# A change to a kernel

A Trainium2 kernel in raw Bass. Each change is traced through the code before it is run; then its result is given, and at the end why.

## The inputs

The reference program's inputs, by name, type and shape:

~~~text
x: float32 [64, 32, 512]
cond_128: float32 [64, 128]
fside_S_0: float32 [32]
L0_cond_W0: float32 [128, 128]
L0_cond_b0: float32 [128]
L0_cond_W1: float32 [128, 128]
L0_cond_b1: float32 [128]
L0_cond_W2: float32 [128, 8]
L0_cond_b2: float32 [8]
L0_cond_weight: float32 [8, 32, 32, 1]
L0_cond_bias_k: float32 [8, 32]
L0_ffn_W_org: float32 [512, 512]
L0_ffn_lora_down: float32 [8, 512, 64]
L0_ffn_lora_up: float32 [8, 64, 512]
L0_ffn_lora_keys: float32 [8, 128]
L0_ffn_Wq: float32 [128, 512]
L1_cond_weight: float32 [32, 8, 9]
L1_cond_c_weight: float32 [32, 128]
L1_ffn_up: float32 [16, 32, 128]
L1_ffn_down: float32 [16, 128, 32]
L1_ffn_perm: int32 [512]
~~~

## The kernel

This version passes the check below. Parts that the changes do not touch are left out, as marked.

~~~python
from contextlib import ExitStack
import numpy as np
import concourse.bass as bass
from concourse import mybir
ALU = mybir.AluOpType
ACT = mybir.ActivationFunctionType
AX = mybir.AxisListType
F32 = mybir.dt.float32
F32R = mybir.dt.float32r
I32 = mybir.dt.int32
P = 128
B, C, L = 64, 32, 512
E, R, KD = 8, 64, 128
NK = 8
H, DH, MH = 16, 32, 128
TAPS, CG = 9, 8
PH = 4
M = L // PH
BG = P // C
NG = 2
NCH = B // (BG * NG)
TN = P * NG
CB = BG * NG
BANK = 512
TPB = BANK // TN
NL = (E * R // P) // TPB
HPB = BANK // TN
NB = H // HPB
HT = H * DH // P
HPT = P // DH
GR = 8
KR = GR // HPB
SCORE_SCALE = 1.0 / (C * float(KD) ** 0.5)
assert NG == 2 and NL == 2
TAPB = 3
PACK_A = dict(condT=B, W0=P, W1=P, W2=NK, b0=1, b1=1, ident=P)
PACK_B = dict(keysT=E, cwT=C, side=C, Wq=L, W3=TAPB * P, dn=H * DH)
def offsets(pack):
    at, out = 0, {}
    for name, n in pack.items():
        out[name] = (at, at + n)
        at += n
    return out, at
def adaln_ffn(nc, x, pack_a, pack_b, wK, bk, b2, Wt, down, up, upf, idx_gather, idx_scatter, out):
# ... lines 45 to 47 left out
    with ctx:
        def sb(name, shape, dt=F32):
            return ctx.enter_context(nc.sbuf_tensor(name, shape, dt))
        def sem(name):
            return ctx.enter_context(nc.semaphore(name))
        def bank(name):
            return ctx.enter_context(nc.psum_tensor(name, [P, BANK], F32))
        ps_a = [bank("ps_a0"), bank("ps_a1")]
        ps_b = [bank("ps_b0"), bank("ps_b1")]
# ... lines 57 to 61 left out
        def A(name):
            return pa[:, col_a[name][0]:col_a[name][1]]
        def Bp(name):
            return pb[:, col_b[name][0]:col_b[name][1]]
# ... lines 66 to 72 left out
        dw_h, dw_l = sb("dw_h", [P, PH, L], F32R), sb("dw_l", [P, PH, L], F32R)
# ... lines 74 to 83 left out
        ig = sb("ig", [P, H], I32)
        isc = sb("isc", [P, HT], I32)
        xs = sb("xs", [P, NG, L])
        yf = sb("yf", [P, 2, L])
        y_h, y_l = sb("y_h", [P, PH, TN], F32R), sb("y_l", [P, PH, TN], F32R)
        ysum = sb("ysum", [P, PH, CB])
        sc_st = sb("sc_st", [CB, 4])
# ... lines 91 to 96 left out
        x1 = sb("x1", [P, NG, L])
        x1p = sb("x1p", [P, CB, M + 2])
# ... lines 99 to 101 left out
        gat = sb("gat", [P, GR, TN], F32R)
        act = sb("act", [P, KR, BANK])
        oT = sb("oT", [P, 2, TN])
        ztab = nc.dram_tensor("ztab", (2 * L, TN), F32, kind="Internal").ap()
        s_pa, s_pb, s_wk, s_idx = sem("pack_a_in"), sem("pack_b_in"), sem("kernels_in"), sem("index_in")
        s_wd, s_ww, s_wu, s_wf = sem("down_in"), sem("worg_in"), sem("up_in"), sem("heads_up_in")
        s_one = sem("ones_set")
# ... lines 109 to 119 left out
        s_rp, s_rt = sem("route_product"), sem("route_set")
        s_hw, s_lw = sem("weights_high"), sem("weights_low")
        s_x = [sem(f"x_in{g}") for g in range(NG)]
        s_mix, s_yf, s_yh, s_yl, s_ys = sem("mixed"), sem("y_full"), sem("y_high"), sem("y_low"), sem("y_summed")
        s_sc, s_sm, s_se, s_sr = sem("scores"), sem("scores_max"), sem("scores_exp"), sem("scores_recip")
        s_cf, s_ct, s_cc = sem("coef_ready"), sem("coef_turned"), sem("coefT_copied")
        s_lo, s_hf, s_hh, s_hl = sem("lora_down"), sem("h_full"), sem("h_high"), sem("h_low")
        s_bu, s_x1 = sem("base_and_up"), sem("x1_ready")
        s_xp = [sem(f"x1_phases{g}") for g in range(NG)]
        s_cv, s_zf, s_zh, s_zl = sem("convolved"), sem("z_full"), sem("z_high"), sem("z_low")
# ... lines 130 to 132 left out
        s_g = [sem(f"gathered{s}") for s in range(GR)]
        s_up, s_ga, s_dn, s_oe = sem("heads_up"), sem("activated"), sem("heads_down"), sem("oT_copied")
        s_so = [sem(f"scattered{s}") for s in range(2)]
        s_ix = sem("index_stepped")
        def before(eng, s, value):
            if not isinstance(value, int) or value > 0:
                eng.wait_ge(s, value)
        block = ctx.enter_context(nc.Block())
        @block.sync
        def _(sp):
            def load_x(i, g):
                before(sp, s_x1, NG * (i - 1) + g + 1)
                sp.dma_start(xs[:, g, :], x[bass.ds((i * NG + g) * P, P), :]).then_inc(s_x[g], 16)
            def phases(i, g):
                sp.wait_ge(s_x1, NG * i + g + 1)
                before(sp, s_xt, NG * (i - 1) + g + 1)
                for b in range(BG):
                    sp.dma_start(x1p[:, BG * g + b, 1:1 + M],
                                 x1[C * b:C * b + C, g, :].rearrange("c (r m) -> c r m", r=PH)).then_inc(s_xp[g], 16)
            def store_z(j, g):
                if g == 0:
                    for s in range(GR):
                        before(sp, s_g[s], 16 * (H // GR) * j)
                cols = slice(P * g, P * g + P)
                sp.wait_ge(s_zh, NG * j + g + 1)
                sp.dma_start(ztab[0:L, cols].rearrange("(m r) t -> m r t", r=PH),
                             z_h[:, :, cols].bitcast(F32)).then_inc(s_zt[g], 16)
                sp.wait_ge(s_zl, NG * j + g + 1)
                sp.dma_start(ztab[L:2 * L, cols].rearrange("(m r) t -> m r t", r=PH),
                             z_l[:, :, cols].bitcast(F32)).then_inc(s_zt[g], 16)
                sp.wait_ge(s_xe, NG * j + g + 1)
                sp.dma_start(out[:, bass.ds(j * TN + P * g, P)].rearrange("(m r) t -> m r t", r=PH),
                             x1T[:, :, cols]).then_inc(s_xo[g], 16)
            def chunk(i, more=True):
                if not isinstance(i, int) or i > 0:
                    for g in range(NG):
                        store_z(i - 1, g)
                for g in range(NG):
                    phases(i, g)
                    if more:
                        load_x(i + 1, g)
            sp.dma_start(pa[:, :], pack_a).then_inc(s_pa, 16)
            sp.dma_start(wK_sb[:, :, :], wK).then_inc(s_wk, 16)
            for g in range(NG):
                load_x(0, g)
            sp.dma_start(stage_w[:, 0, :], down).then_inc(s_wd, 16)
            sp.dma_start(stage_w[:, 1, :], Wt).then_inc(s_ww, 16)
            sp.dma_start(pb[:, :], pack_b).then_inc(s_pb, 16)
            sp.wait_ge(s_lw, 1)
            sp.dma_start(stage_w[:, 0, :], up).then_inc(s_wu, 16)
            sp.wait_ge(s_lw, 2)
            for q in range(HPT):
                sp.dma_start(stage_w[DH * q:DH * q + DH, 1, :], upf).then_inc(s_wf, 16)
            sp.wait_ge(s_pz, 1)
            chunk(0)
            chunk(1)
            with sp.Fori(2, NCH - 1) as i:
                chunk(i)
            chunk(NCH - 1, more=False)
            for g in range(NG):
                store_z(NCH - 1, g)
            for g in range(NG):
                sp.wait_ge(s_xo[g], 16 * NCH)
            for s in range(2):
                sp.wait_ge(s_so[s], 16 * (HT // 2) * NCH)
        @block.gpsimd
        def _(pool):
            limit = pool.alloc_register("limit")
            def value(v):
                if isinstance(v, int):
                    return v
                pool.reg_mov(limit, v)
                return limit
            def gather(j, h):
                free = value(NB * j + (h - GR) // HPB + 1 if h >= GR else NB * (j - 1) + (h + H - GR) // HPB + 1)
                pool.wait_ge(s_ix, 3)
                before(pool, s_up, free)
                pool.indirect_dma_start(
                    out=gat[:, h % GR, :].bitcast(F32), out_offset=None, in_=ztab,
                    in_offset=bass.IndirectOffsetOnAxis(ap=ig[:, h:h + 1], axis=0),
                ).then_inc(s_g[h % GR], 16)
            def scatter(j, t):
                ready = value(HT * j + t + 1)
                pool.wait_ge(s_ix, 3)
                pool.wait_ge(s_oe, ready)
                pool.indirect_dma_start(
                    out=out.rearrange("l (c t) -> (l c) t", t=TN),
                    out_offset=bass.IndirectOffsetOnAxis(ap=isc[:, t:t + 1], axis=0),
                    in_=oT[:, t % 2, :], in_offset=None, compute_op=ALU.add,
                ).then_inc(s_so[t % 2], 16)
            def chunk(j):
                for g in range(NG):
                    pool.wait_ge(s_zt[g], 32 * (j + 1))
                for h in range(GR + HPT):
                    gather(j, h)
                if not isinstance(j, int) or j > 0:
                    done = value(16 * (HT // 2) * j)
                    pool.wait_ge(s_ix, 3)
                    for s in range(2):
                        pool.wait_ge(s_so[s], done)
                    pool.tensor_scalar(isc[:, :], isc[:, :], 1.0, None, ALU.add).then_inc(s_ix, 1)
                    pool.wait_ge(s_ix, j + 3)
                for g in range(NG):
                    pool.wait_ge(s_xo[g], 16 * (j + 1))
                scatter(j, 0)
                for h in range(GR + HPT, H):
                    gather(j, h)
                for t in range(1, HT):
                    scatter(j, t)
            pool.memset(mixer[:, :, :], 0.0).then_inc(s_mz, 1)
            pool.memset(x1p[:, :, :], 0.0).then_inc(s_pz, 1)
            pool.wait_ge(s_idx, 32)
            pool.wait_ge(s_mz, 1)
            pool.wait_ge(s_pz, 1)
            for n, q in enumerate((1, 3)):
                rows = slice(DH * q, DH * q + DH)
                pool.tensor_scalar(ig[rows, :], ig[rows, :], float(L), None, ALU.add).then_inc(s_ix, 1)
                pool.wait_ge(s_ix, n + 1)
            pool.tensor_scalar(isc[:, :], isc[:, :], float(NCH), None, ALU.mult).then_inc(s_ix, 1)
            pool.wait_ge(s_ix, 3)
            chunk(0)
            with pool.Fori(1, NCH) as j:
                chunk(j)
        @block.scalar
        def _(sc):
            def high(dst, src, s, value):
                sc.wait_ge(s, value)
                sc.copy(dst, src).then_inc(s_hw, 1)
            def y_high(i, g):
                before(sc, s_bu, NG * i)
                sc.wait_ge(s_yf, NG * i + g + 1)
                sc.copy(y_h[:, :, P * g:P * g + P],
                        yf[:, g, :].rearrange("p (r t) -> p r t", r=PH)).then_inc(s_yh, 1)
            def scores_exp(i):
                sc.wait_ge(s_sm, 2 * (i + 1))
                sc.activation(coef_e[:, :], ps_c[0:CB, 0:E], ACT.Exp, bias=sc_st[:, 1:2],
                              scale=SCORE_SCALE, accum_out=sc_st[:, 2:3]).then_inc(s_se, 1)
            def z_high(j, g):
                before(sc, s_zt[g], 32 * j)
                sc.wait_ge(s_zf, NG * j + g + 1)
                sc.copy(z_h[:, :, P * g:P * g + P].rearrange("p r (b o) -> p r b o", b=BG),
                        zf[:, g, :].rearrange("p (b r o) -> p r b o", b=BG, r=PH)).then_inc(s_zh, 1)
                before(sc, s_xo[g], 16 * j)
                sc.wait_ge(s_xt, NG * j + g + 1)
                sc.copy(x1T[:, :, P * g:P * g + P].rearrange("p r (b o) -> p r b o", b=BG),
                        ps_b[g][:, :].rearrange("p (b o r) -> p r b o", b=BG, r=PH)).then_inc(s_xe, 1)
            def h_high(i, n):
                before(sc, s_bu, NG * i)
                sc.wait_ge(s_hf, NL * i + n + 1)
                sc.copy(h_h[:, TPB * n:TPB * n + TPB, :], hf[:, n, :, :]).then_inc(s_hh, 1)
            def gelu(j, k):
                sc.wait_ge(s_up, NB * j + k + 1)
                if k >= KR:
                    sc.wait_ge(s_dn, HT * j + (k - KR) * HPB // HPT + 1)
                sc.activation(act[:, k % KR, :], ps_up[k % 2][:, :], ACT.Gelu).then_inc(s_ga, 1)
            def out_tile(j, t):
                sc.wait_ge(s_dn, HT * j + t + 1)
                before(sc, s_so[t % 2], 16 * ((HT // 2) * j + t // 2))
                sc.copy(oT[:, t % 2, :], ps_dn[:, 0:TN]).then_inc(s_oe, 1)
            def heads(j):
                for t in range(HT):
                    for k in range(HPT // HPB):
                        gelu(j, t * (HPT // HPB) + k)
                    if t:
                        out_tile(j, t - 1)
                out_tile(j, HT - 1)
            def chunk(i):
                for g in range(NG):
                    y_high(i, g)
                scores_exp(i)
                for g in range(NG):
                    z_high(i - 1, g)
                for n in range(NL):
                    h_high(i, n)
                heads(i - 1)
            sc.dma_start(bk_sb[:, :], bk).then_inc(s_wk, 16)
            sc.dma_start(b2_sb[:, :], b2).then_inc(s_wk, 16)
            sc.dma_start(ig[:, :], idx_gather).then_inc(s_idx, 16)
# ... lines 311 to 323 left out
            last.then_inc(s_mb, 1)
            for g in range(NG):
                y_high(0, g)
            high(Wt_h[:, :, :].rearrange("p r n -> p (r n)"), stage_w[:, 1, :], s_ww, 16)
            scores_exp(0)
            high(up_h[:, :, :].rearrange("p r n -> p (r n)"), stage_w[:, 0, :], s_wu, 16)
            for n in range(NL):
                h_high(0, n)
            high(upf_s[:, :, :].rearrange("p h m -> p (h m)"), stage_w[:, 1, :], s_wf, 16 * HPT)
            chunk(1)
            with sc.Fori(2, NCH) as i:
                chunk(i)
            for g in range(NG):
                z_high(NCH - 1, g)
            heads(NCH - 1)
        @block.vector
        def _(ve):
            def low(dst, src, high_part, n):
                ve.wait_ge(s_hw, n)
                ve.tensor_tensor(dst, src, high_part.bitcast(F32), ALU.subtract).then_inc(s_lw, 1)
            def y_full(i, g):
                ve.wait_ge(s_mix, NG * i + g + 1)
                bias = mix_bias[:, bass.ds(i * TN + P * g, P)].unsqueeze(1).broadcast_to([P, PH, P])
                ve.tensor_tensor(yf[:, g, :].rearrange("p (r t) -> p r t", r=PH),
                                 ps_a[g][:, :].rearrange("p (r t) -> p r t", r=PH), bias,
                                 ALU.add).then_inc(s_yf, 1)
                ve.wait_ge(s_yf, NG * i + g + 1)
                ve.tensor_reduce(ysum[:, :, BG * g:BG * g + BG],
                                 yf[:, g, :].rearrange("p (r b o) -> p r b o", r=PH, b=BG),
                                 AX.X, ALU.add).then_inc(s_ys, 1)
            def y_low(i, g):
                ve.wait_ge(s_yh, NG * i + g + 1)
                cols = slice(P * g, P * g + P)
                ve.tensor_tensor(y_l[:, :, cols], yf[:, g, :].rearrange("p (r t) -> p r t", r=PH),
                                 y_h[:, :, cols].bitcast(F32), ALU.subtract).then_inc(s_yl, 1)
            def scores_softmax(i):
                ve.wait_ge(s_sc, i + 1)
                ve.reduce_max(sc_st[:, 0:1], ps_c[0:CB, 0:E], AX.X).then_inc(s_sm, 1)
                ve.wait_ge(s_sm, 2 * i + 1)
                ve.tensor_scalar(sc_st[:, 1:2], sc_st[:, 0:1], -SCORE_SCALE, None, ALU.mult).then_inc(s_sm, 1)
                ve.wait_ge(s_se, i + 1)
                ve.reciprocal(sc_st[:, 3:4], sc_st[:, 2:3]).then_inc(s_sr, 1)
                ve.wait_ge(s_sr, i + 1)
                ve.tensor_scalar(coef_b[:, :, :], coef_e[:, :].unsqueeze(2).broadcast_to([CB, E, R]),
                                 sc_st[:, 3:4], None, ALU.mult).then_inc(s_cf, 1)
            def coef_turned(i):
                ve.wait_ge(s_ct, i + 1)
                ve.tensor_copy(coefT[:, :, :],
                               ps_c[:, P:P + PH * CB].rearrange("p (t b) -> p t b", t=PH)).then_inc(s_cc, 1)
            def z_full(j, g):
                ve.wait_ge(s_cv, NG * j + g + 1)
                bias = conv_bias[:, bass.ds(j * TN + P * g, P)].rearrange("p (b o) -> p b o", b=BG)
                ve.tensor_tensor(zf[:, g, :].rearrange("p (b r o) -> p b r o", b=BG, r=PH),
                                 ps_a[g][:, :].rearrange("p (b r o) -> p b r o", b=BG, r=PH),
                                 bias.unsqueeze(2).broadcast_to([P, BG, PH, C]), ALU.add).then_inc(s_zf, 1)
            def z_low(j, g):
                before(ve, s_zt[g], 32 * j)
                ve.wait_ge(s_zh, NG * j + g + 1)
                ve.tensor_tensor(z_l[:, :, P * g:P * g + P].rearrange("p r (b o) -> p r b o", b=BG),
                                 zf[:, g, :].rearrange("p (b r o) -> p r b o", b=BG, r=PH),
                                 z_h[:, :, P * g:P * g + P].bitcast(F32).rearrange("p r (b o) -> p r b o", b=BG),
                                 ALU.subtract).then_inc(s_zl, 1)
            def h_full(i, n):
                ve.wait_ge(s_lo, NL * i + n + 1)
                ve.wait_ge(s_cc, i + 1)
                by = coefT[:, TPB * n:TPB * n + TPB, :].unsqueeze(3).broadcast_to([P, TPB, CB, C])
                ve.tensor_tensor(hf[:, n, :, :].rearrange("p t (b o) -> p t b o", b=CB),
                                 ps_a[n][:, :].rearrange("p (t b o) -> p t b o", t=TPB, b=CB), by,
                                 ALU.mult).then_inc(s_hf, 1)
            def h_low(i, n):
                ve.wait_ge(s_hh, NL * i + n + 1)
                ve.tensor_tensor(h_l[:, TPB * n:TPB * n + TPB, :], hf[:, n, :, :],
                                 h_h[:, TPB * n:TPB * n + TPB, :].bitcast(F32), ALU.subtract).then_inc(s_hl, 1)
            def x1_sum(i, g):
                ve.wait_ge(s_bu, NG * i + g + 1)
                before(ve, s_xp[g], 16 * BG * i)
                ve.tensor_tensor(x1[:, g, :], ps_b[g][:, :], xs[:, g, :], ALU.add).then_inc(s_x1, 1)
            def chunk(i):
                for g in range(NG):
                    y_full(i, g)
                for g in range(NG):
                    y_low(i, g)
                scores_softmax(i)
                z_full(i - 1, 0)
                z_low(i - 1, 0)
                coef_turned(i)
                z_full(i - 1, 1)
                z_low(i - 1, 1)
                for n in range(NL):
                    h_full(i, n)
                    h_low(i, n)
                for g in range(NG):
                    x1_sum(i, g)
            ve.memset(ones[:, :], 1.0).then_inc(s_one, 1)
            ve.wait_ge(s_cp, 3)
            ve.wait_ge(s_wk, 48)
            ve.tensor_tensor(lg[:, :], ps_c[0:B, P:P + NK], b2_sb[:, :], ALU.add).then_inc(s_dv, 1)
            ve.wait_ge(s_dv, 1)
            ve.reduce_max(stat[:, 2:3], lg[:, :], AX.X).then_inc(s_dv, 1)
            ve.wait_ge(s_dv, 2)
            ve.tensor_scalar(stat[:, 0:1], stat[:, 2:3], -1.0, None, ALU.mult).then_inc(s_dv, 1)
            ve.wait_ge(s_ce, 1)
            ve.reciprocal(stat[:, 3:4], stat[:, 1:2]).then_inc(s_dv, 1)
# ... lines 427 to 461 left out
            ve.tensor_tensor(stage_o[:, :].rearrange("p (b o) -> p b o", b=B),
                             A("condT").unsqueeze(2).broadcast_to([P, B, C]),
                             Bp("cwT").unsqueeze(1).broadcast_to([P, B, C]), ALU.mult).then_inc(s_dv, 1)
            for g in range(NG):
                x1_sum(0, g)
            ve.wait_ge(s_bp, 2)
            for n, b in enumerate((*ps_up, ps_dn, ps_c)):
                last = ve.tensor_tensor(
# ... lines 470 to 474 left out
                upf_s[2 * DH:P, :, :].rearrange("p h m -> p (h m)"), 4)
            ve.wait_ge(s_cb, 1)
            chunk(1)
            with ve.Fori(2, NCH) as i:
                chunk(i)
            for g in range(NG):
                z_full(NCH - 1, g)
                z_low(NCH - 1, g)
        @block.tensor
        def _(pe):
            mm = pe.matmul
            def mix(i, g):
                pe.wait_ge(s_x[g], 16 * (i + 1))
                before(pe, s_hf, NL * (i - 1) + g + 1)
                for r in range(PH):
                    last = mm(ps_a[g][:, P * r:P * r + P], xs[:, g, P * r:P * r + P],
                              mixer[:, i * NG + g, :], start=True, stop=True)
                last.then_inc(s_mix, 1)
            def scores(i):
                pe.wait_ge(s_ys, NG * (i + 1))
                before(pe, s_cc, i)
                for r in range(PH):
                    last = mm(ps_c[0:CB, 0:E], ysum[:, r, :], route[:, r, :], start=r == 0, stop=r == PH - 1)
                last.then_inc(s_sc, 1)
            def turn_coef(i):
                pe.wait_ge(s_cf, i + 1)
                for t in range(PH):
                    last = mm(ps_c[:, P + CB * t:P + CB * t + CB], coef_b[:, 2 * t:2 * t + 2, :],
                              A("ident")[0:CB, 0:CB], start=True, stop=True)
                last.then_inc(s_ct, 1)
            def conv(j, g, last_chunk=False):
                pe.wait_ge(s_xp[g], 16 * BG * (j + 1))
                if last_chunk:
                    pe.wait_ge(s_hf, NL * j + g + 1)
                else:
                    pe.wait_ge(s_yf, NG * (j + 1) + g + 1)
                for b in range(BG):
                    for k in range(TAPB):
                        last = mm(ps_a[g][:, P * b:P * b + P], x1p[:, BG * g + b, k:k + M],
                                  Bp("W3")[:, P * k:P * k + P], start=k == 0, stop=k == TAPB - 1)
                last.then_inc(s_cv, 1)
                pe.wait_ge(s_x1, NG * j + g + 1)
                for b in range(BG):
                    last = pe.transpose(ps_b[g][:, P * b:P * b + P], x1p[:, BG * g + b, 1:1 + M], A("ident"))
                last.then_inc(s_xt, 1)
            def split_product(dst, lh, ll, rh, rl, start, stop):
                mm(dst, lh, rh, start=start, stop=False)
                mm(dst, lh, rl, start=False, stop=False)
                return mm(dst, ll, rh, start=False, stop=stop)
            def lora_down(i, n):
                if n == 0:
                    pe.wait_ge(s_yh, NG * (i + 1))
                    pe.wait_ge(s_yl, NG * (i + 1))
                if isinstance(i, int) and i == 0:
                    pe.wait_ge(s_yf, n + 1)
                else:
                    pe.wait_ge(s_zf, NG * (i - 1) + n + 1)
                for t in range(TPB):
                    w = slice(P * (TPB * n + t), P * (TPB * n + t) + P)
                    for r in range(PH):
                        last = split_product(ps_a[n][:, TN * t:TN * t + TN], dw_h[:, r, w], dw_l[:, r, w],
                                             y_h[:, r, :], y_l[:, r, :], r == 0, r == PH - 1)
                last.then_inc(s_lo, 1)
            def up_head(j, h):
                k = h // HPB
                pe.wait_ge(s_g[h % GR], 16 * ((H // GR) * j + h // GR + 1))
                if h % HPB == 0 and k >= 2:
                    pe.wait_ge(s_ga, NB * j + k - 1)
                at = TN * (h % HPB)
                last = mm(ps_up[k % 2][:, at:at + TN], upf_s[:, h, :], gat[:, h % GR, :], start=True, stop=True)
                if h % HPB == HPB - 1:
                    last.then_inc(s_up, 1)
            def down_heads(j, t):
                pe.wait_ge(s_ga, NB * j + (t + 1) * HPT // HPB)
                before(pe, s_oe, HT * j + t)
                for q in range(HPT):
                    h = HPT * t + q
                    at = TN * (h % HPB)
                    last = mm(ps_dn[DH * q:DH * q + DH, 0:TN], Bp("dn")[:, DH * h:DH * h + DH],
                              act[:, (h // HPB) % KR, at:at + TN], start=True, stop=True)
                last.then_inc(s_dn, 1)
            def base_up(i, g, j=None):
                if isinstance(i, int) and i == 0:
                    if g == 0:
                        pe.wait_ge(s_lw, 2)
                else:
                    pe.wait_ge(s_xe, NG * (i - 1) + g + 1)
                cols = slice(P * g, P * g + P)
                heads = iter(range(g * H // NG, (g + 1) * H // NG))
                for s in range(2 * PH):
                    r = s % PH
                    if s == PH and g == 0:
                        pe.wait_ge(s_hh, NL * (i + 1))
                        pe.wait_ge(s_hl, NL * (i + 1))
                        if isinstance(i, int) and i == 0:
                            pe.wait_ge(s_lw, 3)
                    src = (y_h, y_l, Wt_h, Wt_l) if s < PH else (h_h, h_l, up_h, up_l)
                    last = split_product(ps_b[g][:, :], src[0][:, r, cols], src[1][:, r, cols],
                                         src[2][:, r, :], src[3][:, r, :], s == 0, s == 2 * PH - 1)
                    if s == 2 * PH - 1:
                        last.then_inc(s_bu, 1)
                    if j is not None:
                        h = next(heads)
                        up_head(j, h)
                        if h % HPT == 1 and h // HPT > g * HT // NG:
                            down_heads(j, h // HPT - 1)
                if j is not None:
                    down_heads(j, (g + 1) * HT // NG - 1)
            def chunk(i):
                for g in range(NG):
                    mix(i, g)
                scores(i)
                conv(i - 1, 0)
                turn_coef(i)
                conv(i - 1, 1)
                for n in range(NL):
                    lora_down(i, n)
                for g in range(NG):
                    base_up(i, g, i - 1)
            pe.wait_ge(s_pa, 16)
            mm(ps_c[:, 0:B], A("W0"), A("condT"), start=True, stop=True).then_inc(s_cp, 1)
            pe.wait_ge(s_cg, 1)
            mm(ps_dn[:, 0:B], A("W1"), h1[:, :], start=True, stop=True).then_inc(s_cp, 1)
            pe.wait_ge(s_cg, 2)
            mm(ps_c[0:B, P:P + NK], h2[:, :], A("W2"), start=True, stop=True).then_inc(s_cp, 1)
            pe.wait_ge(s_dv, 5)
            pe.transpose(ps_dn[0:NK, P:P + B], lg[:, :], A("ident")[0:B, 0:B]).then_inc(s_cp, 1)
# ... lines 602 to 621 left out
            scores(0)
            pe.wait_ge(s_lw, 1)
            lora_down(0, 0)
            turn_coef(0)
            lora_down(0, 1)
            for g in range(NG):
                base_up(0, g)
            pe.wait_ge(s_dv, 8)
            pe.wait_ge(s_cc, 1)
            for n, b in enumerate((*ps_up, ps_dn, ps_c)):
                last = mm(b[:, :], ones[:, :], stage_o[:, BANK * n:BANK * n + BANK], start=True, stop=True)
            last.then_inc(s_bp, 1)
            pe.wait_ge(s_cb, 1)
            pe.wait_ge(s_lw, 4)
            chunk(1)
            with pe.Fori(2, NCH) as i:
                chunk(i)
            for g in range(NG):
                conv(NCH - 1, g, last_chunk=True)
            for h in range(H):
                up_head(NCH - 1, h)
                if h % HPT == 1 and h > HPT:
                    down_heads(NCH - 1, h // HPT - 1)
            down_heads(NCH - 1, HT - 1)
def phased(a, axis):
    a = np.moveaxis(a, axis, -1)
    a = a.reshape(*a.shape[:-1], M, PH).swapaxes(-1, -2).reshape(*a.shape[:-1], L)
    return np.moveaxis(a, -1, axis)
def conv_blocks(w):
    out = np.zeros((C, PH, TAPB, PH, C), w.dtype)
    for o in range(C):
        rows = slice(o // CG * CG, o // CG * CG + CG)
        for rp in range(PH):
            for k in range(TAPB):
                for r in range(PH):
                    tap = PH * k + rp - r
                    if 0 <= tap < TAPS:
                        out[rows, rp, k, r, o] = w[o, :, tap]
    return out.reshape(P, TAPB * P)
def by_partition(a):
    return a.reshape(-1, P, a.shape[1]).swapaxes(0, 1).reshape(P, -1)
def kernel(**inputs):
# ... lines 664 to 670 left out
    pack_b = [a["L0_ffn_lora_keys"].T, a["L1_cond_c_weight"].T, np.tile(a["fside_S_0"], (P, 1)),
              phased(a["L0_ffn_Wq"], 1), conv_blocks(a["L1_cond_weight"]),
              a["L1_ffn_down"].transpose(1, 0, 2).reshape(MH, H * DH)]
    arrays = {
# ... lines 675 to 677 left out
        "wK": np.tile(wk, (1, 1, BG, 1)).reshape(NK, C, P),
        "bk": a["L0_cond_bias_k"],
        "b2": np.tile(a["L0_cond_b2"], (B, 1)),
# ... lines 681 to 684 left out
        "idx_gather": np.tile(perm.reshape(H, DH).T, (HPT, 1)),
# ... lines 686 to 689 left out
    for name, v in arrays.items():
        v = feed[f"in_{name}"] = np.ascontiguousarray(v)
        args.append(nc.dram_tensor(f"in_{name}", v.shape, mybir.dt.from_np(v.dtype), kind="ExternalInput").ap())
    args.append(nc.dram_tensor("out_t", (L, B * C), F32, kind="ExternalOutput").ap())
# ... lines 694 to 697 left out
~~~

## The check

Each version is built for the chip and then run in the instruction-level simulator with its race detector on. The run must end, and the outputs must be finite and agree with the reference within bounds. A version can fail by a data race, a semaphore race, a deadlock, NaN or inf, wrong values, a read of memory that it has not written, or a refusal by the build. The simulator fills memory that was never written with NaN and refuses most reads of bytes that still belong to an earlier tile.

## Change 1, to the kernel above

~~~diff
--- before.py
+++ after.py
@@ -30,8 +30,9 @@
 HPT = P // DH
 GR = 8
 KR = GR // HPB
+EARLY = 3
 SCORE_SCALE = 1.0 / (C * float(KD) ** 0.5)
-assert NG == 2 and NL == 2
+assert NCH % 2 == 0 and NG == 2 and NL == 2
 TAPB = 3
 PACK_A = dict(condT=B, W0=P, W1=P, W2=NK, b0=1, b1=1, ident=P)
 PACK_B = dict(keysT=E, cwT=C, side=C, Wq=L, W3=TAPB * P, dn=H * DH)
@@ -84,6 +85,7 @@
         ig = sb("ig", [P, H], I32)
         isc = sb("isc", [P, HT], I32)
         xs = sb("xs", [P, NG, L])
+        xr = sb("xr", [P, NG, L])
         yf = sb("yf", [P, 2, L])
         y_h, y_l = sb("y_h", [P, PH, TN], F32R), sb("y_l", [P, PH, TN], F32R)
         ysum = sb("ysum", [P, PH, CB])
@@ -102,7 +104,7 @@
         gat = sb("gat", [P, GR, TN], F32R)
         act = sb("act", [P, KR, BANK])
         oT = sb("oT", [P, 2, TN])
-        ztab = nc.dram_tensor("ztab", (2 * L, TN), F32, kind="Internal").ap()
+        ztab = [nc.dram_tensor(f"ztab{n}", (2 * L, TN), F32, kind="Internal").ap() for n in range(2)]
         s_pa, s_pb, s_wk, s_idx = sem("pack_a_in"), sem("pack_b_in"), sem("kernels_in"), sem("index_in")
         s_wd, s_ww, s_wu, s_wf = sem("down_in"), sem("worg_in"), sem("up_in"), sem("heads_up_in")
         s_one = sem("ones_set")
@@ -120,6 +122,7 @@
         s_rp, s_rt = sem("route_product"), sem("route_set")
         s_hw, s_lw = sem("weights_high"), sem("weights_low")
         s_x = [sem(f"x_in{g}") for g in range(NG)]
+        s_xc = sem("x_kept")
         s_mix, s_yf, s_yh, s_yl, s_ys = sem("mixed"), sem("y_full"), sem("y_high"), sem("y_low"), sem("y_summed")
         s_sc, s_sm, s_se, s_sr = sem("scores"), sem("scores_max"), sem("scores_exp"), sem("scores_recip")
         s_cf, s_ct, s_cc = sem("coef_ready"), sem("coef_turned"), sem("coefT_copied")
@@ -137,11 +140,14 @@
         def before(eng, s, value):
             if not isinstance(value, int) or value > 0:
                 eng.wait_ge(s, value)
+        def there(j):
+            return not isinstance(j, int) or 0 <= j < NCH
         block = ctx.enter_context(nc.Block())
         @block.sync
         def _(sp):
             def load_x(i, g):
-                before(sp, s_x1, NG * (i - 1) + g + 1)
+                before(sp, s_mix, NG * (i - 1) + g + 1)
+                before(sp, s_xc, NG * (i - 1) + g + 1)
                 sp.dma_start(xs[:, g, :], x[bass.ds((i * NG + g) * P, P), :]).then_inc(s_x[g], 16)
             def phases(i, g):
                 sp.wait_ge(s_x1, NG * i + g + 1)
@@ -149,28 +155,28 @@
                 for b in range(BG):
                     sp.dma_start(x1p[:, BG * g + b, 1:1 + M],
                                  x1[C * b:C * b + C, g, :].rearrange("c (r m) -> c r m", r=PH)).then_inc(s_xp[g], 16)
-            def store_z(j, g):
+            def store_z(j, g, odd):
                 if g == 0:
                     for s in range(GR):
-                        before(sp, s_g[s], 16 * (H // GR) * j)
+                        before(sp, s_g[s], 16 * (H // GR) * (j - 1))
                 cols = slice(P * g, P * g + P)
                 sp.wait_ge(s_zh, NG * j + g + 1)
-                sp.dma_start(ztab[0:L, cols].rearrange("(m r) t -> m r t", r=PH),
+                sp.dma_start(ztab[odd][0:L, cols].rearrange("(m r) t -> m r t", r=PH),
                              z_h[:, :, cols].bitcast(F32)).then_inc(s_zt[g], 16)
                 sp.wait_ge(s_zl, NG * j + g + 1)
-                sp.dma_start(ztab[L:2 * L, cols].rearrange("(m r) t -> m r t", r=PH),
+                sp.dma_start(ztab[odd][L:2 * L, cols].rearrange("(m r) t -> m r t", r=PH),
                              z_l[:, :, cols].bitcast(F32)).then_inc(s_zt[g], 16)
                 sp.wait_ge(s_xe, NG * j + g + 1)
                 sp.dma_start(out[:, bass.ds(j * TN + P * g, P)].rearrange("(m r) t -> m r t", r=PH),
                              x1T[:, :, cols]).then_inc(s_xo[g], 16)
-            def chunk(i, more=True):
-                if not isinstance(i, int) or i > 0:
-                    for g in range(NG):
-                        store_z(i - 1, g)
+            def chunk(i, odd, more=True):
+                for g in range(NG):
+                    if there(i - 1):
+                        store_z(i - 1, g, 1 - odd)
+                    if more:
+                        load_x(i + 1, g)
                 for g in range(NG):
                     phases(i, g)
-                    if more:
-                        load_x(i + 1, g)
             sp.dma_start(pa[:, :], pack_a).then_inc(s_pa, 16)
             sp.dma_start(wK_sb[:, :, :], wK).then_inc(s_wk, 16)
             for g in range(NG):
@@ -184,13 +190,14 @@
             for q in range(HPT):
                 sp.dma_start(stage_w[DH * q:DH * q + DH, 1, :], upf).then_inc(s_wf, 16)
             sp.wait_ge(s_pz, 1)
-            chunk(0)
-            chunk(1)
-            with sp.Fori(2, NCH - 1) as i:
-                chunk(i)
-            chunk(NCH - 1, more=False)
-            for g in range(NG):
-                store_z(NCH - 1, g)
+            for i in range(3):
+                chunk(i, i % 2)
+            with sp.Fori(3, NCH - 2, 2) as i:
+                chunk(i, 1)
+                chunk(i + 1, 0)
+            chunk(NCH - 1, 1, more=False)
+            for g in range(NG):
+                store_z(NCH - 1, g, 1)
             for g in range(NG):
                 sp.wait_ge(s_xo[g], 16 * NCH)
             for s in range(2):
@@ -203,12 +210,12 @@
                     return v
                 pool.reg_mov(limit, v)
                 return limit
-            def gather(j, h):
+            def gather(j, h, odd):
                 free = value(NB * j + (h - GR) // HPB + 1 if h >= GR else NB * (j - 1) + (h + H - GR) // HPB + 1)
                 pool.wait_ge(s_ix, 3)
                 before(pool, s_up, free)
                 pool.indirect_dma_start(
-                    out=gat[:, h % GR, :].bitcast(F32), out_offset=None, in_=ztab,
+                    out=gat[:, h % GR, :].bitcast(F32), out_offset=None, in_=ztab[odd],
                     in_offset=bass.IndirectOffsetOnAxis(ap=ig[:, h:h + 1], axis=0),
                 ).then_inc(s_g[h % GR], 16)
             def scatter(j, t):
@@ -220,11 +227,15 @@
                     out_offset=bass.IndirectOffsetOnAxis(ap=isc[:, t:t + 1], axis=0),
                     in_=oT[:, t % 2, :], in_offset=None, compute_op=ALU.add,
                 ).then_inc(s_so[t % 2], 16)
-            def chunk(j):
+            def chunk(j, odd):
                 for g in range(NG):
                     pool.wait_ge(s_zt[g], 32 * (j + 1))
-                for h in range(GR + HPT):
-                    gather(j, h)
+                for h in range(GR):
+                    gather(j, h, odd)
+                if not isinstance(j, int) or j > 0:
+                    scatter(j - 1, HT - 1)
+                for h in range(GR, GR + HPT):
+                    gather(j, h, odd)
                 if not isinstance(j, int) or j > 0:
                     done = value(16 * (HT // 2) * j)
                     pool.wait_ge(s_ix, 3)
@@ -236,8 +247,8 @@
                     pool.wait_ge(s_xo[g], 16 * (j + 1))
                 scatter(j, 0)
                 for h in range(GR + HPT, H):
-                    gather(j, h)
-                for t in range(1, HT):
+                    gather(j, h, odd)
+                for t in range(1, HT - 1):
                     scatter(j, t)
             pool.memset(mixer[:, :, :], 0.0).then_inc(s_mz, 1)
             pool.memset(x1p[:, :, :], 0.0).then_inc(s_pz, 1)
@@ -250,9 +261,12 @@
                 pool.wait_ge(s_ix, n + 1)
             pool.tensor_scalar(isc[:, :], isc[:, :], float(NCH), None, ALU.mult).then_inc(s_ix, 1)
             pool.wait_ge(s_ix, 3)
-            chunk(0)
-            with pool.Fori(1, NCH) as j:
-                chunk(j)
+            chunk(0, 0)
+            with pool.Fori(1, NCH - 1, 2) as j:
+                chunk(j, 1)
+                chunk(j + 1, 0)
+            chunk(NCH - 1, 1)
+            scatter(NCH - 1, HT - 1)
         @block.scalar
         def _(sc):
             def high(dst, src, s, value):
@@ -289,22 +303,36 @@
                 sc.wait_ge(s_dn, HT * j + t + 1)
                 before(sc, s_so[t % 2], 16 * ((HT // 2) * j + t // 2))
                 sc.copy(oT[:, t % 2, :], ps_dn[:, 0:TN]).then_inc(s_oe, 1)
-            def heads(j):
-                for t in range(HT):
-                    for k in range(HPT // HPB):
-                        gelu(j, t * (HPT // HPB) + k)
-                    if t:
-                        out_tile(j, t - 1)
-                out_tile(j, HT - 1)
+            def keep_x(i, g):
+                sc.wait_ge(s_x[g], 16 * (i + 1))
+                before(sc, s_x1, NG * (i - 1) + g + 1)
+                sc.copy(xr[:, g, :], xs[:, g, :]).then_inc(s_xc, 1)
+            def late_heads(j, k):
+                if there(j):
+                    gelu(j, k)
+                    if k % 2 == 0:
+                        out_tile(j, k // 2 - 1)
+            def early_heads(j):
+                for k in range(EARLY):
+                    gelu(j, k)
             def chunk(i):
                 for g in range(NG):
                     y_high(i, g)
                 scores_exp(i)
+                z_high(i - 1, 0)
+                late_heads(i - 2, 3)
                 for g in range(NG):
-                    z_high(i - 1, g)
-                for n in range(NL):
-                    h_high(i, n)
-                heads(i - 1)
+                    keep_x(i, g)
+                h_high(i, 0)
+                late_heads(i - 2, 4)
+                z_high(i - 1, 1)
+                late_heads(i - 2, 5)
+                h_high(i, 1)
+                late_heads(i - 2, 6)
+                late_heads(i - 2, 7)
+                if there(i - 2):
+                    out_tile(i - 2, HT - 1)
+                early_heads(i - 1)
             sc.dma_start(bk_sb[:, :], bk).then_inc(s_wk, 16)
             sc.dma_start(b2_sb[:, :], b2).then_inc(s_wk, 16)
             sc.dma_start(ig[:, :], idx_gather).then_inc(s_idx, 16)
@@ -324,6 +352,8 @@
             last.then_inc(s_mb, 1)
             for g in range(NG):
                 y_high(0, g)
+            for g in range(NG):
+                keep_x(0, g)
             high(Wt_h[:, :, :].rearrange("p r n -> p (r n)"), stage_w[:, 1, :], s_ww, 16)
             scores_exp(0)
             high(up_h[:, :, :].rearrange("p r n -> p (r n)"), stage_w[:, 0, :], s_wu, 16)
@@ -333,9 +363,18 @@
             chunk(1)
             with sc.Fori(2, NCH) as i:
                 chunk(i)
-            for g in range(NG):
-                z_high(NCH - 1, g)
-            heads(NCH - 1)
+            z_high(NCH - 1, 0)
+            late_heads(NCH - 2, 3)
+            late_heads(NCH - 2, 4)
+            z_high(NCH - 1, 1)
+            for k in range(5, NB):
+                late_heads(NCH - 2, k)
+            out_tile(NCH - 2, HT - 1)
+            for k in range(NB):
+                gelu(NCH - 1, k)
+                if k and k % 2 == 0:
+                    out_tile(NCH - 1, k // 2 - 1)
+            out_tile(NCH - 1, HT - 1)
         @block.vector
         def _(ve):
             def low(dst, src, high_part, n):
@@ -374,7 +413,7 @@
                 ve.wait_ge(s_cv, NG * j + g + 1)
                 bias = conv_bias[:, bass.ds(j * TN + P * g, P)].rearrange("p (b o) -> p b o", b=BG)
                 ve.tensor_tensor(zf[:, g, :].rearrange("p (b r o) -> p b r o", b=BG, r=PH),
-                                 ps_a[g][:, :].rearrange("p (b r o) -> p b r o", b=BG, r=PH),
+                                 ps_a[0][:, :].rearrange("p (b r o) -> p b r o", b=BG, r=PH),
                                  bias.unsqueeze(2).broadcast_to([P, BG, PH, C]), ALU.add).then_inc(s_zf, 1)
             def z_low(j, g):
                 before(ve, s_zt[g], 32 * j)
@@ -388,7 +427,7 @@
                 ve.wait_ge(s_cc, i + 1)
                 by = coefT[:, TPB * n:TPB * n + TPB, :].unsqueeze(3).broadcast_to([P, TPB, CB, C])
                 ve.tensor_tensor(hf[:, n, :, :].rearrange("p t (b o) -> p t b o", b=CB),
-                                 ps_a[n][:, :].rearrange("p (t b o) -> p t b o", t=TPB, b=CB), by,
+                                 ps_a[1][:, :].rearrange("p (t b o) -> p t b o", t=TPB, b=CB), by,
                                  ALU.mult).then_inc(s_hf, 1)
             def h_low(i, n):
                 ve.wait_ge(s_hh, NL * i + n + 1)
@@ -397,23 +436,28 @@
             def x1_sum(i, g):
                 ve.wait_ge(s_bu, NG * i + g + 1)
                 before(ve, s_xp[g], 16 * BG * i)
-                ve.tensor_tensor(x1[:, g, :], ps_b[g][:, :], xs[:, g, :], ALU.add).then_inc(s_x1, 1)
-            def chunk(i):
-                for g in range(NG):
-                    y_full(i, g)
+                ve.wait_ge(s_xc, NG * i + g + 1)
+                ve.tensor_tensor(x1[:, g, :], ps_b[g][:, :], xr[:, g, :], ALU.add).then_inc(s_x1, 1)
+            def chunk(i, more=True):
                 for g in range(NG):
                     y_low(i, g)
                 scores_softmax(i)
                 z_full(i - 1, 0)
                 z_low(i - 1, 0)
                 coef_turned(i)
+                h_full(i, 0)
+                h_low(i, 0)
                 z_full(i - 1, 1)
                 z_low(i - 1, 1)
-                for n in range(NL):
-                    h_full(i, n)
-                    h_low(i, n)
-                for g in range(NG):
-                    x1_sum(i, g)
+                h_full(i, 1)
+                h_low(i, 1)
+                sums(i, more)
+            def sums(i, more=True):
+                x1_sum(i, 0)
+                if more:
+                    for g in range(NG):
+                        y_full(i + 1, g)
+                x1_sum(i, 1)
             ve.memset(ones[:, :], 1.0).then_inc(s_one, 1)
             ve.wait_ge(s_cp, 3)
             ve.wait_ge(s_wk, 48)
@@ -462,8 +506,7 @@
             ve.tensor_tensor(stage_o[:, :].rearrange("p (b o) -> p b o", b=B),
                              A("condT").unsqueeze(2).broadcast_to([P, B, C]),
                              Bp("cwT").unsqueeze(1).broadcast_to([P, B, C]), ALU.mult).then_inc(s_dv, 1)
-            for g in range(NG):
-                x1_sum(0, g)
+            sums(0)
             ve.wait_ge(s_bp, 2)
             for n, b in enumerate((*ps_up, ps_dn, ps_c)):
                 last = ve.tensor_tensor(
@@ -475,8 +518,9 @@
                 upf_s[2 * DH:P, :, :].rearrange("p h m -> p (h m)"), 4)
             ve.wait_ge(s_cb, 1)
             chunk(1)
-            with ve.Fori(2, NCH) as i:
+            with ve.Fori(2, NCH - 1) as i:
                 chunk(i)
+            chunk(NCH - 1, more=False)
             for g in range(NG):
                 z_full(NCH - 1, g)
                 z_low(NCH - 1, g)
@@ -485,7 +529,10 @@
             mm = pe.matmul
             def mix(i, g):
                 pe.wait_ge(s_x[g], 16 * (i + 1))
-                before(pe, s_hf, NL * (i - 1) + g + 1)
+                if g == 0:
+                    before(pe, s_zf, NG * (i - 1))
+                else:
+                    before(pe, s_hf, NL * i)
                 for r in range(PH):
                     last = mm(ps_a[g][:, P * r:P * r + P], xs[:, g, P * r:P * r + P],
                               mixer[:, i * NG + g, :], start=True, stop=True)
@@ -504,13 +551,13 @@
                 last.then_inc(s_ct, 1)
             def conv(j, g, last_chunk=False):
                 pe.wait_ge(s_xp[g], 16 * BG * (j + 1))
-                if last_chunk:
-                    pe.wait_ge(s_hf, NL * j + g + 1)
+                if g == 0 and not last_chunk:
+                    pe.wait_ge(s_yf, NG * (j + 1) + 1)
                 else:
-                    pe.wait_ge(s_yf, NG * (j + 1) + g + 1)
+                    before(pe, s_zf, NG * j + g)
                 for b in range(BG):
                     for k in range(TAPB):
-                        last = mm(ps_a[g][:, P * b:P * b + P], x1p[:, BG * g + b, k:k + M],
+                        last = mm(ps_a[0][:, P * b:P * b + P], x1p[:, BG * g + b, k:k + M],
                                   Bp("W3")[:, P * k:P * k + P], start=k == 0, stop=k == TAPB - 1)
                 last.then_inc(s_cv, 1)
                 pe.wait_ge(s_x1, NG * j + g + 1)
@@ -525,14 +572,13 @@
                 if n == 0:
                     pe.wait_ge(s_yh, NG * (i + 1))
                     pe.wait_ge(s_yl, NG * (i + 1))
-                if isinstance(i, int) and i == 0:
-                    pe.wait_ge(s_yf, n + 1)
+                    pe.wait_ge(s_yf, NG * (i + 1))
                 else:
-                    pe.wait_ge(s_zf, NG * (i - 1) + n + 1)
+                    pe.wait_ge(s_hf, NL * i + n)
                 for t in range(TPB):
                     w = slice(P * (TPB * n + t), P * (TPB * n + t) + P)
                     for r in range(PH):
-                        last = split_product(ps_a[n][:, TN * t:TN * t + TN], dw_h[:, r, w], dw_l[:, r, w],
+                        last = split_product(ps_a[1][:, TN * t:TN * t + TN], dw_h[:, r, w], dw_l[:, r, w],
                                              y_h[:, r, :], y_l[:, r, :], r == 0, r == PH - 1)
                 last.then_inc(s_lo, 1)
             def up_head(j, h):
@@ -553,14 +599,16 @@
                     last = mm(ps_dn[DH * q:DH * q + DH, 0:TN], Bp("dn")[:, DH * h:DH * h + DH],
                               act[:, (h // HPB) % KR, at:at + TN], start=True, stop=True)
                 last.then_inc(s_dn, 1)
-            def base_up(i, g, j=None):
+            def pair(j, k):
+                if there(j):
+                    for h in range(HPB * k, HPB * k + HPB):
+                        up_head(j, h)
+            def base_up(i, g, heads=()):
                 if isinstance(i, int) and i == 0:
-                    if g == 0:
-                        pe.wait_ge(s_lw, 2)
+                    pe.wait_ge(s_lw, 2)
                 else:
                     pe.wait_ge(s_xe, NG * (i - 1) + g + 1)
                 cols = slice(P * g, P * g + P)
-                heads = iter(range(g * H // NG, (g + 1) * H // NG))
                 for s in range(2 * PH):
                     r = s % PH
                     if s == PH and g == 0:
@@ -573,24 +621,30 @@
                                          src[2][:, r, :], src[3][:, r, :], s == 0, s == 2 * PH - 1)
                     if s == 2 * PH - 1:
                         last.then_inc(s_bu, 1)
-                    if j is not None:
-                        h = next(heads)
-                        up_head(j, h)
-                        if h % HPT == 1 and h // HPT > g * HT // NG:
-                            down_heads(j, h // HPT - 1)
-                if j is not None:
-                    down_heads(j, (g + 1) * HT // NG - 1)
-            def chunk(i):
-                for g in range(NG):
-                    mix(i, g)
+                    for at, work, j, n in heads:
+                        if at == s and there(j):
+                            work(j, n)
+            def down(j, t):
+                if there(j):
+                    down_heads(j, t)
+            def chunk(i, more=True):
                 scores(i)
                 conv(i - 1, 0)
+                pair(i - 2, 3)
                 turn_coef(i)
+                lora_down(i, 0)
+                down(i - 2, 1)
+                pair(i - 2, 4)
                 conv(i - 1, 1)
-                for n in range(NL):
-                    lora_down(i, n)
-                for g in range(NG):
-                    base_up(i, g, i - 1)
+                pair(i - 2, 5)
+                lora_down(i, 1)
+                down(i - 2, 2)
+                pair(i - 2, 6)
+                base_up(i, 0, [(1, pair, i - 2, 7), (4, down, i - 2, 3)])
+                if more:
+                    for g in range(NG):
+                        mix(i + 1, g)
+                base_up(i, 1, [(1, pair, i - 1, 0), (3, pair, i - 1, 1), (6, down, i - 1, 0), (7, pair, i - 1, 2)])
             pe.wait_ge(s_pa, 16)
             mm(ps_c[:, 0:B], A("W0"), A("condT"), start=True, stop=True).then_inc(s_cp, 1)
             pe.wait_ge(s_cg, 1)
@@ -624,8 +678,10 @@
             lora_down(0, 0)
             turn_coef(0)
             lora_down(0, 1)
-            for g in range(NG):
-                base_up(0, g)
+            base_up(0, 0)
+            for g in range(NG):
+                mix(1, g)
+            base_up(0, 1)
             pe.wait_ge(s_dv, 8)
             pe.wait_ge(s_cc, 1)
             for n, b in enumerate((*ps_up, ps_dn, ps_c)):
@@ -634,15 +690,24 @@
             pe.wait_ge(s_cb, 1)
             pe.wait_ge(s_lw, 4)
             chunk(1)
-            with pe.Fori(2, NCH) as i:
+            with pe.Fori(2, NCH - 1) as i:
                 chunk(i)
-            for g in range(NG):
-                conv(NCH - 1, g, last_chunk=True)
-            for h in range(H):
-                up_head(NCH - 1, h)
-                if h % HPT == 1 and h > HPT:
-                    down_heads(NCH - 1, h // HPT - 1)
-            down_heads(NCH - 1, HT - 1)
+            chunk(NCH - 1, more=False)
+            conv(NCH - 1, 0, last_chunk=True)
+            pair(NCH - 2, 3)
+            down(NCH - 2, 1)
+            pair(NCH - 2, 4)
+            conv(NCH - 1, 1, last_chunk=True)
+            pair(NCH - 2, 5)
+            down(NCH - 2, 2)
+            pair(NCH - 2, 6)
+            pair(NCH - 2, 7)
+            down(NCH - 2, 3)
+            for k in range(NB):
+                pair(NCH - 1, k)
+                if k and k % 2 == 0:
+                    down(NCH - 1, k // 2 - 1)
+            down(NCH - 1, HT - 1)
 def phased(a, axis):
     a = np.moveaxis(a, axis, -1)
     a = a.reshape(*a.shape[:-1], M, PH).swapaxes(-1, -2).reshape(*a.shape[:-1], L)
~~~

### Trace

1. The diff in order.
 - `EARLY = 3`, and an assert that NCH is even.
 - `xr` in SBUF (2 × 512 × 4 = 4 KiB per partition), two DRAM `ztab` tables, semaphore `s_xc`, helper `there`.
 - SP: `load_x` waits on `s_mix` and `s_xc`; `store_z` picks a table by parity; chunks are re-ordered and their loops step by 2.
 - Pool: gathers pick a table by parity; `scatter(j - 1, HT - 1)` moves into the next chunk.
 - Scalar: `heads` becomes `early_heads` and `late_heads`; `keep_x` is added; the tail is rewritten.
 - Vector: `z_full` reads ps_a[0], `h_full` reads ps_a[1], `x1_sum` reads `xr`; `y_full(i + 1)` moves into `sums(i)`.
 - PE: conv uses ps_a[0], lora uses ps_a[1]; `mix(i + 1)` sits between the two `base_up` calls; head work is spread over two chunks.

2. Constants: NCH = 8, NG = 2, NB = 8 (gelu steps k), HT = 4 (output tiles t), HPT = 4, HPB = 2, GR = 8, KR = 4. The SP loop `Fori(3, 6, 2)` makes trips 3 and 5, so it covers chunks 3 to 6; with 0 to 2 before and 7 after, all eight run, with matching parity. Pool covers 0, then 1 to 6, then 7.

3. Does ps_a[0] have every hand-over? `mix(i+1,0)` waits `s_zf >= 2i`, which is z_full(i-1,1). `conv(i-1,0)` waits `s_yf >= 2i+1`, which is y_full(i,0). `conv(i-1,1)` waits `s_zf >= 2(i-1)+1`, which is z_full(i-1,0). In the tail, conv(7,0) waits s_zf 14 and conv(7,1) waits 15. Each previous reader has finished, so the Trainium skill's warning about two engines on one bank and quadrant is met.

4. And ps_a[1]? `lora_down(i,0)` waits `s_yf >= 2(i+1)`, so y_full(i,1) has read the bank. `lora_down(i,1)` waits `s_hf >= 2i+1`. `mix(i+1,1)` waits `s_hf >= 2(i+1)`. All three hand-overs are covered.

5. Can `xs` be overwritten too early? Its readers are mix (PE) and keep_x (Scalar). `load_x(i,g)` waits for both at count 2(i-1)+g+1. `xr` is written by keep_x before `x1_sum`, which waits `s_xc >= 2i+g+1`; the next keep_x waits on `s_x1`. Both buffers are ordered, and `xr` has a writer before its first read.

6. Does the moved `y_full(i+1)` clobber yf or ysum? y_low(i,g) waits s_yh, so y_high(i,g) has read yf. scores_softmax(i) waits s_sc, so PE has read ysum. In the prologue, `sums(0)` needs mix(1,g), hence load_x(1,g), hence s_mix 1 and 2 and keep_x(0,g); SP arrives there after s_lw 2, which PE also needs for base_up(0,0). Part of the prologue (vector lines 427 to 461, PE lines 602 to 621) is left out; nothing printed shows a cycle there.

7. ps_up and act slots: gelu(j,k) for k ≥ 4 waits `s_dn >= 4j + (k-4)//2 + 1`. For k < 4, the preceding `out_tile(i - 2, HT - 1)` on Scalar has waited for s_dn 4(j-1)+4, which covers all reads of the prior chunk. pair(j,0) comes after down(j-1,3), which waited s_ga 8j. These close.

8. Question: does every tile still get an `out_tile`? The removed `heads(j)` called t = 0, 1, 2 in its loop and t = 3 after it. The new code has:
 - `early_heads(j)`: `for k in range(EARLY): gelu(j, k)`, so k = 0, 1, 2 and no out_tile.
 - `late_heads(j,k)`: `if k % 2 == 0: out_tile(j, k // 2 - 1)`, called with k = 3 to 7, so k = 4 gives t = 1 and k = 6 gives t = 2.
 - `out_tile(i - 2, HT - 1)` gives t = 3.
 Tile 0 would belong to k = 2, which is in `early_heads`, where nothing calls it. Only the last chunk's loop, with `if k and k % 2 == 0`, calls t = 0. For j = 0 to 6, out_tile(j,0) is never issued.

9. Who waits for it? `down_heads(j,t)` has `before(pe, s_oe, HT * j + t)`, and out_tile is the only printed incrementer of s_oe. Chunk by chunk:
 - PE chunk(1), base_up(1,1): pair(0,0), pair(0,1), down(0,0) (value 0, no wait), pair(0,2). s_up becomes 3, s_dn 1.
 - Scalar chunk(1) ends with gelu(0,0) to gelu(0,2). s_ga = 3, s_oe = 0.
 - PE chunk(2), first Fori trip: scores(2), conv(1,0), pair(0,3) (s_up = 4), turn_coef(2), lora_down(2,0), then down(0,1). It needs s_ga ≥ 4 and s_oe ≥ 1.
 - Scalar chunk(2): late_heads(0,3) runs gelu(0,3), so s_ga = 4; 3 is odd, so no out_tile. Then keep_x(2,0), keep_x(2,1), h_high(2,0).
 - late_heads(0,4) begins with gelu(0,4), which waits `s_up >= 5`.

10. Does anything raise either count? s_up 5 comes from pair(0,4), which follows down(0,1) in PE's stream. The first s_oe increment is out_tile(0,1), after gelu(0,4) in Scalar's stream. PE waits for Scalar and Scalar for PE. Pool also stops at scatter(0,0), whose `ready` is 1. Its gathers 0 to 11 have already been issued (gathers 8 to 11 need s_up of at most 2), so pair(0,3) is not what blocks.

11. Does the run get that far? keep_x(2,g) needs load_x(2,g), issued in SP chunk(1) after s_mix and s_xc 3 or 4, and s_x1 up to 4; all are met within chunk(1). store_z(0,g) precedes those loads and needs only z_high, z_low and s_xe of chunk 0, which Scalar and Vector reach. No earlier stop appears.

12. Without the hang, tile 0 would also go unscattered in its turn, giving wrong values; that is never reached. The bank and `xs`/`xr` hand-overs and the table parity held above. The forecast is a certain hang on every schedule: PE at down_heads(0,1) on s_oe, Scalar at gelu(0,4) on s_up.

Verdict before the run: it deadlocks (chance of passing: 2 in 100).

### Result

The version deadlocked.

~~~text
DeadlockException: Deadlock detected!
simulate(): machine quiescent with 21 timeline(s) still parked — deadlock:
  Core 0: ACT waits for PE, PE waits for ACT.
  The program has branches, so an instruction said to be still to come may never run.
  Core 0: ACT is stuck at I-2620 (FusedRegOps, just before kernel.py:301): heads_up (Sem165) is 4 and must be >= 5. PE I-1951 (Matmult, kernel.py:590) adds 1 on each pass of its loop, and PE is stuck in that loop at I-1992; 28 more instructions would add to it.
  Core 0: PE is stuck at I-1992 (Matmult, kernel.py:599): oT_copied (Sem168) is 0 and must be >= 1. ACT I-1072 (TensorCopy, kernel.py:305) would add 1, but comes 4 instructions after I-2620, where ACT is stuck; 9 more instructions would add to it.
  Core 0: SP is stuck at I-123 (DMACopy, kernel.py:164): z_high (Sem149) is 3 and must be >= 4. ACT I-1028 (TensorCopy, kernel.py:287) adds 1 on each pass of its loop, and ACT is stuck in that loop at I-2620; 3 more instructions would add to it.
  Core 0: PL is stuck at I-428 (RegisterMove, just before kernel.py:225): oT_copied (Sem168) is 0 and must be >= 1. ACT I-1072 (TensorCopy, kernel.py:305) would add 1, but c
~~~

## Trying a fix

Steps 8 to 10 found it. ACT's `heads_up` 4, needed 5, is `gelu(0,4)`; PE's `oT_copied` 0, needed 1, is `down_heads(0,1)`. The Pool line, cut short, shows the same zero. `early_heads` must supply `out_tile(j, 0)` after k = 2, where the removed `heads` had it.

~~~diff
--- before.py
+++ after.py
@@ -316,4 +316,6 @@
                 for k in range(EARLY):
                     gelu(j, k)
+                    if k and k % 2 == 0:
+                        out_tile(j, k // 2 - 1)
             def chunk(i):
                 for g in range(NG):
~~~

Each chunk again makes four `s_oe` increments, in tile order. `out_tile(j,0)` needs `s_dn` 4j+1, which `down(j,0)` gives before `pair(j,2)`, and `s_so[0]` 32j, met by `scatter(j-1,2)`, issued in the prior Pool chunk. Neither wait closes a cycle. The remaining risk is a fault past chunk 2 that the hang hid, in the moved last scatter, the two tables or the tail; their counts close when recounted. Chance of passing: 88 in 100.

The patched version passed the check.

The pass confirms that ACT and PE no longer block each other and that the counts close to the end (not run on a chip). The patch cures the fault and gives up no part of the change. One phrase is false: "after k = 2, where the removed `heads` had it"; that loop called it after `gelu(j, 3)`. The call could also follow `gelu(j, 3)` in `late_heads`, by count, not run.

## Why change 1 failed

The deciding rule, that a wait needs an increment that does not itself stand behind that wait in the streams, comes from the code. Before the change, the old `heads` loop made the call at t = 1, ahead of any gelu that PE would release only after the second down product. The same cycle would hang a chip (not run).

The trace in hindsight. The forecast was right, by the real cause. Step 8 decided it by listing which t each `out_tile` call yields; steps 9 and 10 closed the cycle, and all three hold. Step 6 left the unprinted part of the prologue open; the run settles that no stop occurs there, since PE and ACT reached their loops. Step 12's "wrong values" without the hang does not follow (counted, not run): the streams hold only 7 × 3 + 4 = 25 increments of s_oe, while the last scatter waits for 32, so Pool would stop too. The patched version has the missing tile 0, so that second fault is gone.

To carry over. When a loop that pairs producer and consumer calls is split into early and late parts, list every index each part still calls, and check each count that another engine's wait expects.
